# Expert phase: precomputed hidden blocks of experts 2 and 3 activated in place and fed straight to the output matmuls, with the waits of `outputs` and `gelus` rearranged; scratch of `parts` moved from PSUM to SBUF

A Trainium2 kernel in raw Bass, reviewed for correctness before it was run.

## The reference

~~~python
import numpy as np
import jax
import jax.numpy as jnp
def _softmax(x, axis=-1):
    return jax.nn.softmax(x, axis=axis)
def _gelu(x):
    return jax.nn.gelu(x, approximate=True)
def _silu(x):
    return jax.nn.silu(x)
def _sigmoid(x):
    return jax.nn.sigmoid(x)
def _layernorm(x, axis=-1, eps=1e-05):
    m = jnp.mean(x, axis=axis, keepdims=True)
    v = jnp.var(x, axis=axis, keepdims=True)
    return (x - m) / jnp.sqrt(v + eps)
def _scatter_add(tgt, idx, src, axis=0):
    return tgt.at[idx].add(src)
def _segment_sum(src, seg, n):
    return jax.ops.segment_sum(src, seg, n)
kernel_name = 'mk_adaln_d1_jaxref_r8_f686fd'
def setup_inputs(seed: int=0):
    np.random.seed(seed)
    _w = jnp.asarray
    def _L0_attn_setup():
        import jax, jax.numpy as jnp
        import numpy as np
        D_MODEL = 128
        D_STATE = 128
        HEAD_DIM = 64
        EXPAND = 2
        K = 4
        N_GROUPS = 1
        D_INNER = EXPAND * D_MODEL
        N_HEADS = D_INNER // HEAD_DIM
        D_PROJ = 2 * D_INNER + 2 * N_GROUPS * D_STATE + N_HEADS
        EPS = 1e-06
        def _rmsnorm(x, w):
            return x * jax.lax.rsqrt(jnp.mean(x * x, axis=-1, keepdims=True) + EPS) * w
        key = jax.random.key(seed)
        ks = jax.random.split(key, 8)
        B, L = (2, 256)
        x = jax.random.normal(ks[0], (B, L, D_MODEL), jnp.float32)
        norm_w = jnp.ones((D_MODEL,), jnp.float32)
        in_proj_w = jax.random.normal(ks[1], (D_PROJ, D_MODEL), jnp.float32) / np.sqrt(D_MODEL).astype(np.float32)
        conv_w = jax.random.normal(ks[2], (D_INNER, K), jnp.float32) / np.sqrt(K).astype(np.float32)
        conv_b = jnp.zeros((D_INNER,), jnp.float32)
        A_log = jnp.log(jax.random.uniform(ks[3], (N_HEADS,), jnp.float32) * 15.0 + 1.0)
        D = jnp.ones((N_HEADS,), jnp.float32)
        dt_bias = jnp.log(jax.random.uniform(ks[4], (N_HEADS,), jnp.float32) * 0.099 + 0.001)
        out_proj_w = jax.random.normal(ks[5], (D_MODEL, D_INNER), jnp.float32) / np.sqrt(D_INNER).astype(np.float32)
        return dict(x=x, norm_w=norm_w, in_proj_w=in_proj_w, conv_w=conv_w, conv_b=conv_b, A_log=A_log, D=D, dt_bias=dt_bias, out_proj_w=out_proj_w)
    _L0_attn_in = _L0_attn_setup()
    def _L0_ffn_setup():
        import jax, jax.numpy as jnp
        import numpy as np
        B, SEQ, DIM = (2, 512, 128)
        E, S = (8, 64)
        HID = 4 * DIM
        SCALE = DIM ** 0.5
        def rmsnorm(x, gamma):
            n = jnp.linalg.norm(x, axis=-1, keepdims=True)
            return x / jnp.maximum(n, 1e-12) * SCALE * gamma
        key = jax.random.key(seed)
        ks = jax.random.split(key, 4)
        w_init = lambda k, shape: jax.random.normal(k, shape, dtype=jnp.float32) * 0.02
        return {'x': jax.random.normal(ks[0], (B, SEQ, DIM), dtype=jnp.float32), 'norm_gamma': jnp.ones((DIM,), jnp.float32), 'slot_norm_gamma': jnp.ones((DIM,), jnp.float32), 'slot_embeds': jax.random.normal(ks[1], (E, S, DIM), dtype=jnp.float32), 'w1': w_init(ks[2], (E, DIM, HID)), 'b1': jnp.zeros((E, HID), jnp.float32), 'w2': w_init(ks[3], (E, HID, DIM)), 'b2': jnp.zeros((E, DIM), jnp.float32)}
    _L0_ffn_in = _L0_ffn_setup()
    _L0_c = _w((lambda *s: np.random.randn(*s).astype(np.float32) * 0.05)(8, 128))
    _L0_wmod = _w((lambda *s: np.random.randn(*s).astype(np.float32) * 0.05)(128, 6 * 128) * 128 ** (-0.5))
    _d = {'L0_attn_x': _L0_attn_in['x'], 'L0_attn_norm_w': _L0_attn_in['norm_w'], 'L0_attn_in_proj_w': _L0_attn_in['in_proj_w'], 'L0_attn_conv_w': _L0_attn_in['conv_w'], 'L0_attn_conv_b': _L0_attn_in['conv_b'], 'L0_attn_A_log': _L0_attn_in['A_log'], 'L0_attn_D': _L0_attn_in['D'], 'L0_attn_dt_bias': _L0_attn_in['dt_bias'], 'L0_attn_out_proj_w': _L0_attn_in['out_proj_w'], 'L0_ffn_norm_gamma': _L0_ffn_in['norm_gamma'], 'L0_ffn_slot_norm_gamma': _L0_ffn_in['slot_norm_gamma'], 'L0_ffn_slot_embeds': _L0_ffn_in['slot_embeds'], 'L0_ffn_w1': _L0_ffn_in['w1'], 'L0_ffn_b1': _L0_ffn_in['b1'], 'L0_ffn_w2': _L0_ffn_in['w2'], 'L0_ffn_b2': _L0_ffn_in['b2'], 'L0_c': _L0_c, 'L0_wmod': _L0_wmod}
    _x0 = _d['L0_attn_x']
    _d['L0_attn_x'] = jax.random.normal(jax.random.fold_in(jax.random.key(seed), 1), (8, 256, 128), dtype=_x0.dtype)
    del _x0
    return _d
def reference(L0_attn_x, L0_attn_norm_w, L0_attn_in_proj_w, L0_attn_conv_w, L0_attn_conv_b, L0_attn_A_log, L0_attn_D, L0_attn_dt_bias, L0_attn_out_proj_w, L0_ffn_norm_gamma, L0_ffn_slot_norm_gamma, L0_ffn_slot_embeds, L0_ffn_w1, L0_ffn_b1, L0_ffn_w2, L0_ffn_b2, L0_c, L0_wmod):
    def _L0_attn_ref(x, norm_w, in_proj_w, conv_w, conv_b, A_log, D, dt_bias, out_proj_w):
        import jax, jax.numpy as jnp
        import numpy as np
        D_MODEL = 128
        D_STATE = 128
        HEAD_DIM = 64
        EXPAND = 2
        K = 4
        N_GROUPS = 1
        D_INNER = EXPAND * D_MODEL
        N_HEADS = D_INNER // HEAD_DIM
        D_PROJ = 2 * D_INNER + 2 * N_GROUPS * D_STATE + N_HEADS
        EPS = 1e-06
        def _rmsnorm(x, w):
            return x * jax.lax.rsqrt(jnp.mean(x * x, axis=-1, keepdims=True) + EPS) * w
        batch, L, _ = x.shape
        residual = x
        xn = _rmsnorm(x, norm_w)
        proj = jnp.einsum('bld,pd->blp', xn, in_proj_w)
        i = 0
        z = proj[:, :, i:i + D_INNER]
        i += D_INNER
        x_ssm = proj[:, :, i:i + D_INNER]
        i += D_INNER
        bc = N_GROUPS * D_STATE
        Bm = proj[:, :, i:i + bc].reshape(batch, L, N_GROUPS, D_STATE)
        i += bc
        Cm = proj[:, :, i:i + bc].reshape(batch, L, N_GROUPS, D_STATE)
        i += bc
        dt_raw = proj[:, :, i:i + N_HEADS]
        xp = jnp.pad(x_ssm, ((0, 0), (K - 1, 0), (0, 0)))
        x_conv = conv_b
        for k in range(K):
            x_conv = x_conv + xp[:, k:k + L, :] * conv_w[:, k]
        x_conv = jax.nn.silu(x_conv)
        xh = x_conv.reshape(batch, L, N_HEADS, HEAD_DIM)
        dt = jax.nn.softplus(dt_raw + dt_bias)
        dA = jnp.exp(-jnp.exp(A_log) * dt)
        dtx = dt[..., None] * xh
        gidx = jnp.arange(N_HEADS) // (N_HEADS // N_GROUPS)
        Bg = Bm[:, :, gidx, :]
        Cg = Cm[:, :, gidx, :]
        def step(h, inp):
            dA_t, dtx_t, B_t, C_t = inp
            h = h * dA_t[:, :, None, None] + dtx_t[..., None] * B_t[:, :, None, :]
            y_t = jnp.einsum('bhpn,bhn->bhp', h, C_t)
            return (h, y_t)
        h0 = jnp.zeros((batch, N_HEADS, HEAD_DIM, D_STATE), jnp.float32)
        xs = (jnp.swapaxes(dA, 0, 1), jnp.swapaxes(dtx, 0, 1), jnp.swapaxes(Bg, 0, 1), jnp.swapaxes(Cg, 0, 1))
        _, ys = jax.lax.scan(step, h0, xs)
        y = jnp.swapaxes(ys, 0, 1) + D[None, None, :, None] * xh
        y = y.reshape(batch, L, D_INNER) * jax.nn.silu(z)
        return residual + jnp.einsum('bli,di->bld', y, out_proj_w)
    def _L0_ffn_ref(x, norm_gamma, slot_norm_gamma, slot_embeds, w1, b1, w2, b2):
        import jax, jax.numpy as jnp
        import numpy as np
        B, SEQ, DIM = (2, 512, 128)
        E, S = (8, 64)
        HID = 4 * DIM
        SCALE = DIM ** 0.5
        def rmsnorm(x, gamma):
            n = jnp.linalg.norm(x, axis=-1, keepdims=True)
            return x / jnp.maximum(n, 1e-12) * SCALE * gamma
        xn = rmsnorm(x, norm_gamma)
        sn = rmsnorm(slot_embeds, slot_norm_gamma)
        logits = jnp.einsum('bnd,esd->bnes', xn, sn)
        dispatch = jax.nn.softmax(logits, axis=1)
        b, n, e, s = logits.shape
        combine = jax.nn.softmax(logits.reshape(b, n, e * s), axis=-1)
        slots = jnp.einsum('bnd,bnes->besd', xn, dispatch)
        h = jnp.einsum('besd,edh->besh', slots, w1) + b1[None, :, None, :]
        h = jax.nn.gelu(h, approximate=False)
        eo = jnp.einsum('besh,ehd->besd', h, w2) + b2[None, :, None, :]
        eo = eo.reshape(b, e * s, DIM)
        out = jnp.einsum('bmd,bnm->bnd', eo, combine)
        return out
    x = L0_attn_x
    mod = (_silu(L0_c) @ L0_wmod).reshape(L0_c.shape[0], 6, 1, -1)
    sa, ca, ga, sb, cb, gb = (mod[:, 0], mod[:, 1], mod[:, 2], mod[:, 3], mod[:, 4], mod[:, 5])
    ga = (2 * (ga >= 0) - 1) * jnp.maximum(jnp.abs(ga), 0.25)
    gb = (2 * (gb >= 0) - 1) * jnp.maximum(jnp.abs(gb), 0.25)
    h = _layernorm(x, axis=-1) * (1 + ca) + sa
    x = x + ga * _L0_attn_ref(h, L0_attn_norm_w, L0_attn_in_proj_w, L0_attn_conv_w, L0_attn_conv_b, L0_attn_A_log, L0_attn_D, L0_attn_dt_bias, L0_attn_out_proj_w)
    h = _layernorm(x, axis=-1) * (1 + cb) + sb
    x = x + gb * _L0_ffn_ref(h, L0_ffn_norm_gamma, L0_ffn_slot_norm_gamma, L0_ffn_slot_embeds, L0_ffn_w1, L0_ffn_b1, L0_ffn_w2, L0_ffn_b2)
    return x
_drawn_inputs = setup_inputs
def setup_inputs(seed=0):
    import zlib
    import numpy as np
    out = dict(_drawn_inputs(seed))
    spreads = {'L0_attn_norm_w': (1.0, 0.2),
     'L0_attn_conv_b': (0.0, 0.282),
     'L0_attn_D': (1.0, 0.6),
     'L0_ffn_norm_gamma': (1.0, 0.6),
     'L0_ffn_slot_norm_gamma': (1.0, 0.6),
     'L0_ffn_b1': (0.0, 0.8),
     'L0_ffn_b2': (0.0, 0.381)}
    factors = {'L0_ffn_w1': 4.969, 'L0_ffn_w2': 4.505}
    for name, (base, spread) in spreads.items():
        noise = np.random.default_rng([zlib.crc32(name.encode()), seed]).standard_normal(out[name].shape)
        drawn = base * np.exp(spread * noise) if base else spread * noise
        out[name] = jnp.asarray(drawn.astype(out[name].dtype))
    for name, factor in factors.items():
        out[name] = (out[name] * factor).astype(out[name].dtype)
    return out
~~~

## The kernel before

This version passed the check below.

Parts that the change does not touch are left out, as marked.

~~~python
import concourse.bass as bass
from concourse import mybir
from contextlib import ExitStack
def kernel_body(
    nc: bass.Bass,
    x: bass.AP,
    norm_w: bass.AP,
    in_proj_w: bass.AP,
    conv_w: bass.AP,
    conv_b: bass.AP,
    A_log: bass.AP,
    D: bass.AP,
    dt_bias: bass.AP,
    out_proj_w: bass.AP,
    norm_gamma: bass.AP,
    slot_norm_gamma: bass.AP,
    slot_embeds: bass.AP,
    w1: bass.AP,
    b1: bass.AP,
    w2: bass.AP,
    b2: bass.AP,
    c: bass.AP,
    wmod: bass.AP,
    out: bass.AP,
):
    fp32, bf16, fp16 = mybir.dt.float32, mybir.dt.bfloat16, mybir.dt.float16
    ALU = mybir.AluOpType
    ACT = mybir.ActivationFunctionType
    AX = mybir.AxisListType
    B, L, DM = x.shape
    H = A_log.shape[0]
    DI = out_proj_w.shape[1]
    HD = DI // H
    TAPS = conv_w.shape[1]
    E, S, _ = slot_embeds.shape
    HID = w1.shape[2]
    P = 128
    CT = DI // P
    NT = L // P
    SL = E * S
    MT = SL // P
    HC = HID // P
    BP = 2
    TP = BP * NT
    W = BP * L
    LN_EPS, RMS_EPS, NORM_FLOOR = 1e-5, 1e-6, 1e-12
    ROWS = in_proj_w.shape[0]
    ROW_BLOCKS = ROWS // P
    Z0, X0, B0, C0 = 0, DI, 2 * DI, 2 * DI + P
    DT0 = 2 * DI + 2 * P
    ATANH = [1.0, 0.3333333366026371, 0.19999853165964765, 0.14296178997154504, 0.10853287900394966,
             0.1161216461223146]
    PART_ROW = 32
    ctx = ExitStack()
    with ctx:
        def sb(name, shape, dt=fp32):
            return ctx.enter_context(nc.sbuf_tensor(name, shape, dt))
        per_pass = {}
        def sem(name, count=1):
            per_pass[name] = count
            return name, [ctx.enter_context(nc.semaphore(f"{name}_{j}")) for j in range(2)]
        def wait(eng, s, j, it, k=None):
            name, sems = s
            n = per_pass[name]
            eng.wait_ge(sems[j], it * n + (n if k is None else k))
        def wait_before(eng, s, j, it):
            name, sems = s
# ... lines 68 to 100 left out
        RCB = RB2 + E
        RNW = RCB + CT
        RG, RSG = RNW + 1, RNW + 2
        VR = RSG + 1
# ... lines 105 to 131 left out
        BT = two("BT", [P, W])
        CTr = two("CTr", [P, W])
        dv = two("dv", [P, 8, TP * H])
        Q = two("Q", [P, TP, P], bf16)
# ... lines 136 to 149 left out
        bank = [ctx.enter_context(nc.psum_tensor(f"bank{i}", [P, 512], fp32)) for i in range(8)]
        s_c, s_vec, s_wmod, s_wmod_b, s_w, s_dt, s_wo, s_se, s_small = [
            ctx.enter_context(nc.semaphore(n))
            for n in ("s_c", "s_vec", "s_wmod", "s_wmod_b", "s_w", "s_dt", "s_wo", "s_se", "s_small")]
        s_pool = ctx.enter_context(nc.semaphore("s_pool"))
        s_pe0 = ctx.enter_context(nc.semaphore("s_pe0"))
        s_dve0 = ctx.enter_context(nc.semaphore("s_dve0"))
        s_act0 = ctx.enter_context(nc.semaphore("s_act0"))
        s_ready = ctx.enter_context(nc.semaphore("s_ready"))
        s_mod = ctx.enter_context(nc.semaphore("s_mod"))
        s_eo_ones = ctx.enter_context(nc.semaphore("s_eo_ones"))
# ... lines 161 to 215 left out
        STEPS = {"norm1": 2, "rest": 18}
# ... lines 217 to 223 left out
        AHEAD, AHEAD_B = 2, B // 2
# ... lines 225 to 233 left out
        s_rows_bc = ctx.enter_context(nc.semaphore("s_rows_bc"))
        eo_sum = ctx.enter_context(nc.semaphore("eo_sum"))
        eo_ps = ctx.enter_context(nc.semaphore("eo_ps"))
        eo_done = ctx.enter_context(nc.semaphore("eo_done"))
# ... lines 238 to 240 left out
        rden_done = ctx.enter_context(nc.semaphore("rden_done"))
        rden = two("rden", [P, NT])
        mod_dram = nc.dram_tensor("mod_dram", (B, 6 * P), fp32, kind="Internal").ap()
        PASSES = B // (2 * BP)
        EARLY = B - BP
# ... lines 246 to 248 left out
        N_VEC, N_SMALL = 16 * 6, 16 * (3 + H)
        POOL_IDENT, POOL_IDENT_B, POOL_ALL = 2, 12, 16
        POOL_SE = POOL_ALL + 2
        PE_C, PE_MOD, PE_W, PE_VEC, PE_ROWS, PE_WO, PE_SE = 1, (2, 5), 3, 4, 6, 7, 8
        DVE_C, DVE_CS, DVE_VEC, DVE_G, DVE_ROWS, DVE_GATED = 1, 3, 4, 5, 6, 10
        ACT_TANH = 1
        ACT_WIN = ACT_TANH + 2
        ACT_SE = ACT_WIN + MT
        ACT_SE_UNIT = ACT_SE + 1
        ACT_SMALL = ACT_SE_UNIT + 1
        ACT_WO = ACT_SMALL + 1
        ACT_SN = ACT_WO + 1
        ACT_RSM = ACT_SN + 1
# ... lines 262 to 270 left out
        def of_batch(bi):
            return slice(bi * NT, (bi + 1) * NT)
        def tile_cols(t, n=P):
            return slice(t * n, t * n + n)
        block = ctx.enter_context(nc.Block())
        @block.sync
        def _(sp):
# ... lines 278 to 333 left out
            for j in range(2):
                wait(sp, xnT_ps, j, PASSES - 1)
                sp.dma_start(w1_ahead[j], w1[AHEAD + j:AHEAD + j + 1, :, :].rearrange("o d h -> d (o h)")
                             ).then_inc(w1_ahead_in[1][j], 16)
            for j in range(2):
# ... lines 339 to 348 left out
            for it in range(E // 2 - 1):
                for j in range(2):
                    wait(sp, hid_ps, j, it)
                    load_w1(j, it + 1)
                sp.wait_ge(eo_ps, 2 * (it + 1))
# ... lines 354 to 364 left out
        def _(pool):
# ... lines 366 to 387 left out
            def slot_roots():
# ... lines 389 to 391 left out
                nc.gpsimd.tensor_tensor(se_r[:, :], se_r[:, :], neg_half[:, 0:MT], ALU.pow).then_inc(s_pool, 1)
            def inverse_root(kind, done, at, ready, src, k, tiles):
                def visit(j, it):
                    wait(pool, done, j, it, k)
                    nc.gpsimd.tensor_scalar(root[j][:, tiles], src(j)[:, tiles],
                                            (LN_EPS, RMS_EPS, NORM_FLOOR ** 2 / DM)[kind], None,
                                            ALU.max if kind == 2 else ALU.add).then_inc(pool_own[1][j], 1)
                    wait(pool, pool_own, j, it, at)
                    nc.gpsimd.tensor_tensor(root[j][:, tiles], root[j][:, tiles], neg_half[:, tiles], ALU.pow
                                            ).then_inc(ready[1][j], 1)
# ... lines 402 to 427 left out
            def softplus(j, it):
                d = dv[j]
                wait(pool, nabs_done, j, it)
                nc.gpsimd.tensor_scalar(d[:, VV, :], d[:, VV, :], 0.0, None, ALU.max).then_inc(pool_own[1][j], 1)
# ... lines 432 to 436 left out
                nc.gpsimd.tensor_tensor(d[:, U4, :], d[:, U2, :], d[:, U2, :], ALU.mult)
                for k, to in ((0, DTH), (2, EDT), (4, PP)):
                    q = nc.gpsimd.tensor_scalar(d[:, to, :], d[:, U2, :], 2.0 * ATANH[k + 1], 2.0 * ATANH[k],
                                                ALU.mult, ALU.add)
                q.then_inc(pool_own[1][j], 1)
                wait(pool, pool_own, j, it, POOL_DT + 4)
                nc.gpsimd.tensor_tensor(d[:, PP, :], d[:, PP, :], d[:, U4, :], ALU.mult).then_inc(pool_own[1][j], 1)
                wait(pool, pool_own, j, it, POOL_DT + 5)
                nc.gpsimd.tensor_tensor(d[:, PP, :], d[:, PP, :], d[:, EDT, :], ALU.add).then_inc(pool_own[1][j], 1)
                wait(pool, pool_own, j, it, POOL_DT + 6)
                nc.gpsimd.tensor_tensor(d[:, PP, :], d[:, PP, :], d[:, U4, :], ALU.mult).then_inc(pool_own[1][j], 1)
                wait(pool, pool_own, j, it, POOL_DT + 7)
                nc.gpsimd.tensor_tensor(d[:, PP, :], d[:, PP, :], d[:, DTH, :], ALU.add).then_inc(pool_own[1][j], 1)
                wait(pool, pool_own, j, it, POOL_DT + 8)
                nc.gpsimd.tensor_tensor(d[:, PP, :], d[:, PP, :], d[:, U, :], ALU.mult).then_inc(pool_own[1][j], 1)
                wait(pool, pool_own, j, it, POOL_DT + 9)
                nc.gpsimd.tensor_tensor(d[:, DTH, :], d[:, PP, :], d[:, VV, :], ALU.add).then_inc(pool_own[1][j], 1)
                if it == 0:
                    pool.wait_ge(s_act0, ACT_SMALL)
# ... lines 456 to 470 left out
        def _(pe):
# ... lines 472 to 490 left out
            for n in range(ROW_BLOCKS):
                q = nc.tensor.transpose(bank[1 + n // 4][:, tile_cols(n % 4)], w_nat[:, n, :], ident[:, :])
            pe.wait_ge(s_dt, 16)
            nc.tensor.transpose(bank[2][:, 2 * P:2 * P + H], dt_nat[:, :], ident[0:H, 0:H]).then_inc(s_pe0, 1)
# ... lines 495 to 503 left out
            def t_wo():
                pe.wait_ge(s_dve0, DVE_ROWS)
                pe.wait_ge(s_wo, 16)
                for k in range(CT):
                    q = nc.tensor.transpose(bank[7][:, tile_cols(k)], wo_nat[:, tile_cols(k)], ident[:, :])
                q.then_inc(s_pe0, 1)
            def t_slot_embeds():
                pe.wait_ge(s_act0, ACT_SE_UNIT)
                for m in range(MT):
                    q = nc.tensor.transpose(bank[4][:, tile_cols(m)], se_nat[:, m, :], ident[:, :])
                q.then_inc(s_pe0, 1)
            pe.wait_ge(s_pool, POOL_ALL)
            def t_xn(j, it):
                wait(pe, xn_done, j, it)
                wait_before(pe, comb_done, j, it)
                if j == 1 and it == 0:
                    pe.wait_ge(s_act0, ACT_WO)
                for t in range(TP):
                    q = nc.tensor.transpose(bank[4 * j + 3][:, tile_cols(t)], xntok[j][:, t, 0:P], ident[:, :])
                q.then_inc(xnT_ps[1][j], 1)
            def t_xn2(bi):
# ... lines 525 to 531 left out
            def project1(j, it):
# ... lines 533 to 536 left out
                for t in range(TP):
                    q = mm(b3[:, t * H:(t + 1) * H], xnT[j][:, tile_cols(t)], winT[:, DT0:ROWS])
                q.then_inc(proj_ps[1][j], 1)
                wait_before(pe, slots_done, j, it)
# ... lines 541 to 560 left out
            def running_sums(j, it):
                wait(pe, w_done, j, it)
                wait(pe, silu_done, j, it, 1)
                o = bank[4 * j + 2]
                mm(o[:, 0:TP * H], causal[:, :], dv[j][:, WD, :], stop=False)
                w4 = dv[j][:, WD, :].rearrange("p (b n h) -> p b n h", b=BP, n=NT)
                o4 = o[:, 0:TP * H].rearrange("p (b n h) -> p b n h", b=BP, n=NT)
                mm(o4[:, :, 1, :], ones_sq[:, :], w4[:, :, 0, :], start=False).then_inc(cum_ps[1][j], 1)
            def part_rows(j, it):
                wait(pe, parts_done, j, it)
                o = bank[4 * j + 2][:, :].bitcast(bf16)
                for t in range(TP):
                    q = nc.tensor.transpose(o[:, tile_cols(t)], Q[j][:, t, :], ident_b[:, :])
                q.then_inc(parts_ps[1][j], 1)
            def t_xh(j, it):
                for bi in range(BP):
                    wait(pe, g_done, j, it, bi + 1)
                    wait(pe, silu_done, j, it, 4)
                    for n in range(NT):
                        for k in range(CT):
                            t = bi * NT + n
                            q = nc.tensor.transpose(bank[4 * j + bi][:, tile_cols(n * CT + k)],
                                                    xhT[j][:, k, tile_cols(t)], ident[:, :])
                    q.then_inc(xht_ps[1][j], 1)
            def segment(f):
                def visit(j, it):
# ... lines 587 to 595 left out
                    if g < 2:
                        mm(o[:, :], ksm[j][:, bi * L:bi * L + P],
                           rsm[j][:, 2 * g:2 * g + 2, bi * L:(bi + 1) * L], stop=False)
                        mm(o[:, :].rearrange("p (h t) -> p h t", h=2)[:, :, 0:P], ident_b[:, :],
                           future[:, :].unsqueeze(1).broadcast_to((P, 2, P)), start=False).then_inc(seg_ps[1][j], 1)
                    else:
                        mm(o[:, :], ksm[j][:, bi * L + P:bi * L + L],
                           rsm[j][:, :, bi * L + P:(bi + 1) * L], stop=False)
# ... lines 604 to 606 left out
            def y_of(bi):
                def visit(j, it):
# ... lines 609 to 616 left out
                    for g in range(NT):
                        for h in range(H):
                            o = bank[4 * j + bi][(h % 2) * HD:(h % 2 + 1) * HD, (h // 2) * L:(h // 2 + 1) * L]
                            if g == 0:
                                s = seg_m[j][:, h // 2, (h % 2) * L:(h % 2 + 1) * L]
                            else:
                                o, s = o[:, P:L], seg_m[j][:, 2, tile_cols(h)]
                            q = nc.tensor.matmul(o, dtx[j][:, bi * NT + g, h * HD:(h + 1) * HD], s, start=False,
                                                 stop=g == NT - 1, skip_group_check=True)
                    q.then_inc(y_ps[1][j], 1)
                return visit
            def project_out(bi):
                def visit(j, it):
                    wait(pe, yg_done, j, it, bi + 1)
                    wait(pe, basis_done, j, it)
                    for n in range(NT):
                        t = bi * NT + n
                        for k in range(CT):
                            q = mm(bank[4 * j + bi][:, tile_cols(n)], xhT[j][:, k, tile_cols(t)], wo_gated[j][:, bi, k, :],
                                   start=k == 0, stop=k == CT - 1)
                    q.then_inc(o_ps[1][j], 1)
# ... lines 638 to 642 left out
            def logits(bi):
                def visit(j, it):
                    wait(pe, xn2T_done, j, it, bi + 1)
                    if bi:
                        wait(pe, comb_done, j, it, 2)
                    else:
                        wait(pe, seg_done, j, it)
                        if it == PASSES - 1:
                            wait(pe, pre_done, j, 0)
                    for n in range(NT):
                        mm(by_token(j, bi, n)[:, :], xn2T[j][:, tile_cols(bi * NT + n)],
                           snT[:, :]).then_inc(lt_ps[1][j], 1)
                return visit
            def t_logits(bi):
                def visit(j, it):
                    if bi:
                        wait(pe, slotsT_done, j, it, bi)
                    else:
                        wait(pe, xn2T_done, j, it, 2)
                    wait(pe, lt_done, j, it, 2 * bi + 2)
                    for m in range(MT):
                        o = by_slot(j, bi, m // 2)
                        for n in range(NT):
                            at = (m % 2) * L + n * P
                            q = nc.tensor.matmul(o[:, at:at + P], lt_sb[j][:, n, tile_cols(m)], ident[:, :],
                                                 is_transpose=True, start=at == 0, stop=at == 512 - P,
                                                 skip_group_check=True)
                        if m % 2:
                            q.then_inc(ls_ps[1][j], 1)
                return visit
            def shifts(bi):
                def visit(j, it):
                    wait(pe, rshift_done, j, it, bi + 1)
                    wait(pe, cshift_done, j, it, bi + 1)
                    for n in range(NT):
                        for m in range(MT):
                            q = nc.tensor.matmul(by_token(j, bi, n)[:, tile_cols(m)],
                                                 cshift[j][:, m:m + 1].broadcast_to((P, P)), neg_ident[:, :],
                                                 start=False, stop=True, skip_group_check=True)
                        q.then_inc(shift_ps[1][j], 1)
                    for m2 in range(2):
                        for n in range(NT):
                            q = nc.tensor.matmul(by_slot(j, bi, m2)[:, :].rearrange("p (m t) -> p m t", m=2)[:, :, tile_cols(n)],
                                                 rshift[j][:, n:n + 1].broadcast_to((P, P)),
                                                 neg_ident[:, :].unsqueeze(1).broadcast_to((P, 2, P)),
# ... lines 688 to 690 left out
            def fill_slots(bi):
                def visit(j, it):
                    wait(pe, disp_done, j, it, 2 * bi + 2)
                    for m in range(MT):
                        o = by_token(j, bi, m // 2)[:, (m % 2) * (P + 1):(m % 2 + 1) * (P + 1)]
                        for n in range(NT):
                            q = mm(o, e_disp[j][:, n, tile_cols(m)], xn2tok[j][:, bi * NT + n, :],
                                   start=n == 0, stop=n == NT - 1)
                        if m % 2:
                            q.then_inc(slots_ps[1][j], 1)
                return visit
            def t_slots(bi):
                def visit(j, it):
                    wait(pe, slots_done, j, it, bi + 1)
                    wait(pe, comb_done, j, it, 2 * bi + 2)
                    for m in range(MT):
                        q = nc.tensor.transpose(bank[4 * j + 2][:, tile_cols(m)], slots[j][:, m, :], ident[:, :])
                    q.then_inc(slotsT_ps[1][j], 1)
                return visit
# ... lines 710 to 722 left out
            def ahead_hidden(j):
                def visit():
# ... lines 725 to 727 left out
                    wait(pe, w1_ahead_in, j, 0)
                    for k in range(HC):
                        q = mm(bank[4 * j + 2 + k // 2][:, tile_cols(k % 2, AHEAD_B * S)], w1_ahead[j][:, tile_cols(k)],
                               slotsT[:, AHEAD + j, 0:AHEAD_B, :].rearrange("p b s -> p (b s)"))
                        if k % 2:
                            q.then_inc(pre_ps[1][j], 1)
                return visit
            def early_hidden():
                wait(pe, slotsT_done, 0, PASSES - 1)
                wait(pe, slotsT_done, 1, 0)
                wait(pe, w1_in, 0, 0)
                for k in range(HC):
                    nc.tensor.matmul(bank[k][:, 0:EARLY * S], w1_sb[0][:, tile_cols(k)],
                                     slotsT[:, 0, 0:EARLY, :].rearrange("p b s -> p (b s)"),
                                     start=True, stop=False, skip_group_check=True)
            pipeline(pe, visits, once=[(0, lambda: first_mods(1)), (1, mod_products), (3, t_wo), (5, t_slot_embeds),
                                       (100.5, ahead_hidden(0)), (104.5, ahead_hidden(1)), (124, early_hidden)])
            for j in range(2):
                wait(pe, slotsT_done, j, PASSES - 1)
            def hidden(it):
                for j in range(2):
                    wait(pe, w1_in, j, it)
                    e = it * 2 + j
                    b0 = EARLY if e == 0 else AHEAD_B if e in (AHEAD, AHEAD + 1) else 0
                    for k in range(HC):
                        if j == 0:
                            wait_before(pe, gelu_done, 1, it)
                        else:
                            wait(pe, gelu_done, 0, it, k + 1)
                        nc.tensor.matmul(bank[k][:, b0 * S:], w1_sb[j][:, tile_cols(k)],
                                         slotsT[:, it * 2 + j, b0:, :].rearrange("p b s -> p (b s)"),
                                         start=e > 0, stop=True, skip_group_check=True).then_inc(hid_ps[1][j], 1)
            def outputs(it):
                if it >= 2:
                    pe.wait_ge(eo_done, 2 * (it - 1))
                for g in range(2):
                    o = bank[4 + 2 * (it % 2) + g]
                    for k in range(HC):
                        if g == 0:
                            for j in range(2):
                                wait(pe, w2_in, j, it)
                                wait(pe, gelu_done, j, it, k + 1)
                        for b in range(4):
                            for j in range(2):
                                at = (4 * g + b) * S
                                q = nc.tensor.matmul(o[j * S:(j + 1) * S, tile_cols(b)],
                                                     act_h[j][k // 2][:, k % 2, at:at + S], w2_sb[j][:, k, :],
                                                     start=k == 0 and b == 0, stop=k == HC - 1,
                                                     skip_group_check=True)
                    q.then_inc(eo_ps, 1)
            for it in range(E // 2):
                hidden(it)
                outputs(it)
            def combine(b):
                j, it = b % 2, b // 2
                for n in range(NT):
                    for m in range(MT):
                        q = mm(bank[2 * j + n][:, 0:P + 1], combT[:, b, m, tile_cols(n)], eo[:, b, m, :],
                               start=m == 0, stop=m == MT - 1)
                    q.then_inc(comb_out_ps[1][j], 1)
            pe.wait_ge(s_eo_ones, 1)
            for b in range(B):
                if b % 4 == 0:
                    pe.wait_ge(eo_done, E - 1 + b // 4)
                wait_before(pe, y_out, b % 2, b // 2)
                combine(b)
        @block.scalar
        def _(act):
            A = nc.scalar.activation
            act.dma_start(wmod_sb[:, 0:2 * P], wmod[:, 0:2 * P]).then_inc(s_wmod, 16)
            nc.scalar.preload_act_table(ACT.Exp)
            act.wait_ge(s_dve0, DVE_C)
            A(cs_t[:, :], cT[:, :], ACT.Tanh, scale=0.5).then_inc(s_act0, 1)
            act.dma_start(dt_nat[:, :], in_proj_w[DT0:ROWS, :]).then_inc(s_dt, 16)
            vecs = [
                (RB1, E * HC, b1.rearrange("e (c p) -> (e c) p", p=P)),
                (RB2, E, b2),
                (RCB, CT, conv_b.rearrange("(c p) -> c p", p=P)),
                (RNW, 1, norm_w.rearrange("(o p) -> o p", o=1)),
                (RG, 1, norm_gamma.rearrange("(o p) -> o p", o=1)),
# ... lines 808 to 821 left out
            def scale_win():
                act.wait_ge(s_dve0, DVE_VEC)
                act.wait_ge(s_pe0, PE_W)
                w = vecT[:, RNW:RNW + 1]
                A(winT[:, 0:512], bank[1][:, :], ACT.Identity, scale=w).then_inc(s_act0, 1)
                A(winT[:, 512:ROWS], bank[2][:, 0:ROWS - 512], ACT.Identity, scale=w).then_inc(s_act0, 1)
# ... lines 828 to 869 left out
            def first_tap(j, it):
                for k in range(CT):
                    wait(act, proj_ps, j, it, k + 2)
                    A(xcT[j][:, k, :], bank[4 * j + k][:, :], ACT.Identity, bias=vecT[:, RCB + k:RCB + k + 1],
                      scale=convw[:, k, TAPS - 1:TAPS]).then_inc(xbc_done[1][j], 1)
                wait(act, proj_ps, j, it, 4)
                A(BT[j][:, :], bank[4 * j + 2][:, :], ACT.Copy).then_inc(xbc_done[1][j], 1)
            def exp_dt(j, it):
                wait(act, nabs_done, j, it)
                A(dv[j][:, EDT, :], dv[j][:, NABS, :], ACT.Exp).then_inc(edt_done[1][j], 1)
            def copy_c(j, it):
                wait(act, proj_ps, j, it, 5)
# ... lines 882 to 919 left out
                        wait(act, shift_ps, j, it, 4 * bi + NT + m2 + 1)
                        A(combT[:, mods(j, it, bi), 2 * m2:2 * m2 + 2, :].rearrange("p b m t -> p (b m t)"),
                          bank[4 * j + (0, 2)[bi] + m2][:, :], ACT.Exp).then_inc(comb_done[1][j], 1)
                return visit
            def copy_slotsT(bi):
                def visit(j, it):
                    wait(act, slotsT_ps, j, it, bi + 1)
                    A(slotsT[:, :, mods(j, it, bi), :].rearrange("p e b s -> p e (b s)"),
                      bank[4 * j + 2][:, :].rearrange("p (e s) -> p e s", e=E),
                      ACT.Identity, scale=vecT[:, RG:RG + 1]).then_inc(slotsT_done[1][j], 1)
                return visit
            def copy_ahead(j):
                def visit():
                    for n in range(HC // 2):
                        wait(act, pre_ps, j, 0, n + 1)
                        if j == 0:
                            wait(act, basis_done, n, PASSES - 1)
                        A(pre[j][n], bank[4 * j + 2 + n][:, :], ACT.Copy).then_inc(pre_done[1][j], 1)
                return visit
            visits = [((0, 6, 53, 56), mean_squares1), ((3, 12, 61, 65), copy_xnT), ((7, 14, 63, 68), exp_dt),
                      ((8, 15, 64, 69), first_tap), ((9, 17, 66, 73), copy_c), ((16, 22, 70, 76), silu_z(0)),
                      ((18, 24, 71, 78), silu_z(1)), ((19, 25, 72, 79), silu_x(0)), ((20, 26, 74, 80), silu_x(1)),
                      ((21, 29, 75, 83), copy_scores), ((23, 31, 77, 85), copy_parts), ((27, 33, 81, 87), decay(0)),
                      ((28, 34, 82, 88), decay(1)), ((30, 35, 84, 89), decay(2)), ((32, 38, 86, 92), decay(3)),
                      ((36, 39, 90, 93), decay(4)), ((37, 40, 91, 94), decay(5)),
                      ((41, 42, 95, 98), mean_squares2(0)), ((43, 47, 96, 101), mean_squares2(1)),
                      ((44, 48, 97, 102), copy_xn2T(0)), ((45, 49, 99, 103), copy_logits(0)),
                      ((46, 50, 100, 104), copy_xn2T(1)), ((51, 52, 105, 106), exps(0)),
                      ((54, 57, 107, 109), copy_logits(1)), ((55, 58, 108, 110), copy_slotsT(0)),
                      ((59, 60, 111, 112), exps(1)), ((62, 67, 113, 114), copy_slotsT(1))]
            pipeline(act, visits, once=[(1, scale_win), (2, slot_squares), (4, unit_slots), (5, small_rows),
                                        (10, copy_wo), (11, copy_sn), (13, lambda: rsm_rows(1).then_inc(s_act0, 1)),
                                        (97.5, copy_ahead(0)), (101.5, copy_ahead(1))])
            def gelus(it):
                for j in range(2):
                    e = it * 2 + j
                    b1_of = [vecT[:, RB1 + e * HC + k:RB1 + e * HC + k + 1] for k in range(HC)]
                    for k in range(HC):
                        o, at = act_h[j][k // 2][:, k % 2, :], 0
                        if it:
                            act.wait_ge(eo_ps, 2 * it)
                        if e in (AHEAD, AHEAD + 1):
                            at = AHEAD_B * S
                            A(o[:, 0:at], pre[j][k // 2][:, tile_cols(k % 2, at)], ACT.Gelu, bias=b1_of[k])
                        wait(act, hid_ps, j, it, k + 1)
                        A(o[:, at:], bank[k][:, at:], ACT.Gelu, bias=b1_of[k]).then_inc(gelu_done[1][j], 1)
            for it in range(E // 2):
                gelus(it)
        @block.vector
        def _(dve):
            V = nc.vector
            n0 = [0]
            def step0(q):
                n0[0] += 1
                q.then_inc(s_dve0, 1)
                dve.wait_ge(s_dve0, n0[0])
            dve.wait_ge(s_pe0, PE_C)
            step0(V.tensor_copy(cT[:, :], bank[0][:, P:P + B]))
            assert n0[0] == DVE_C
            dve.wait_ge(s_act0, ACT_TANH)
            step0(V.scalar_tensor_tensor(cs[:, :], cs_t[:, :], 1.0, cT[:, :], ALU.add, ALU.mult))
            step0(V.tensor_scalar(cs[:, :], cs[:, :], 0.5, None, ALU.mult))
            assert n0[0] == DVE_CS
            done = [{own_norm1[0]: 0, own_rest[0]: 0} for _ in range(2)]
            def step(j, it, q, own=own_rest):
                name, sems = own
                done[j][name] = done[j][name] % per_pass[name] + 1
                q.then_inc(sems[j], 1)
                wait(dve, own, j, it, done[j][name])
            def x1_tile(j, it, t, n=1):
                return x1tok[:, bass.ds(it * 2 * TP + (j * TP + t), n), :]
            def layer_input(layer, j, it, t):
                if layer == 0:
                    return xin[j][:, t, :]
                return x1_tile(j, it, t).rearrange("p t d -> p (t d)")
            def statistics_of(j, it, layer, tiles, own, done_signal):
                for t in tiles:
                    q = V.bn_stats(bst[j][:, t, :], layer_input(layer, j, it, t))
                step(j, it, q, own)
                for t in tiles:
                    q = V.bn_aggr(mv[j][:, t, :], bst[j][:, t, :])
                q.then_inc(done_signal[1][j], 1)
# ... lines 1002 to 1011 left out
            def vectors():
                dve.wait_ge(s_pe0, PE_VEC)
                step0(V.tensor_copy(vecT[:, :], bank[0][:, 0:VR]))
                assert n0[0] == DVE_VEC
                step0(V.tensor_tensor(g_all[:, :], vecT[:, RG:RG + 1], vecT[:, RSG:RSG + 1], ALU.mult))
                assert n0[0] == DVE_G
            def gate_of(g, sg):
# ... lines 1019 to 1034 left out
            def mod_of(j, it, bi, m):
                if it == 0 and m < 2:
                    return bank[5 + j][:, (2 * bi + m) * P:(2 * bi + m + 1) * P]
                return mods_bc[j][:, bi, m, :]
# ... lines 1039 to 1050 left out
            def centre1(j, it):
                if it:
                    wait(dve, mods_in, j, it)
                else:
                    dve.wait_ge(s_pe0, PE_MOD[j])
                wait(dve, var_done, j, it)
# ... lines 1057 to 1076 left out
            def dt_in(j, it):
                wait(dve, proj_ps, j, it, 1)
                d = dv[j]
                step(j, it, V.tensor_tensor(d[:, VV, :].rearrange("p (t h) -> p t h", h=H),
                                            bank[4 * j + 3][:, 0:TP * H].rearrange("p (t h) -> p t h", h=H),
# ... lines 1082 to 1084 left out
            def softplus_steps(j, it):
                wait(dve, edt_done, j, it)
                d = dv[j]
                yield V.tensor_scalar(d[:, U, :], d[:, EDT, :], 2.0, None, ALU.add)
                V.reciprocal(d[:, U, :], d[:, U, :]).then_inc(rec_done[1][j], 1)
            def conv_steps(j, it):
                for k in range(CT):
                    wait(dve, xbc_done, j, it, k + 1)
                    acc = xcT[j][:, k, :].rearrange("p (b t) -> p b t", b=BP)
                    src = bank[4 * j + k][:, :].rearrange("p (b t) -> p b t", b=BP)
                    for back in range(1, TAPS):
                        q = V.scalar_tensor_tensor(acc[:, :, back:L], src[:, :, 0:L - back],
                                                   convw[:, k, TAPS - 1 - back:TAPS - back],
                                                   acc[:, :, back:L], ALU.mult, ALU.add)
                        if back < TAPS - 1:
                            yield q
                    q.then_inc(conv_done[1][j], 1)
                    yield None
            def conv_and_softplus(j, it):
                name, sems = own_rest
                chains, last = [conv_steps(j, it), softplus_steps(j, it)], [0, 0]
                while any(chains):
                    for n in range(2):
                        if chains[n] is None:
                            continue
                        if last[n]:
                            wait(dve, own_rest, j, it, last[n])
                        last[n] = 0
                        try:
                            q = next(chains[n])
                        except StopIteration:
                            chains[n] = None
                            continue
                        if q is not None:
                            done[j][name] = done[j][name] % per_pass[name] + 1
                            last[n] = done[j][name]
                            q.then_inc(sems[j], 1)
            def parts(j, it):
                wait(dve, cum_ps, j, it)
                cum = bank[4 * j + 2][:, 0:TP * H].rearrange("p (t h) -> p t h", h=H)
                r = bank[4 * j + 2][:, TP * H:2 * TP * H].rearrange("p (t h) -> p t h", h=H)
                def part(i):
                    return Q[j][:, :, PART_ROW + i * H:PART_ROW + (i + 1) * H]
                step(j, it, V.tensor_copy(part(0), cum))
                step(j, it, V.tensor_tensor(r, cum, part(0), ALU.subtract))
                step(j, it, V.tensor_copy(part(1), r))
                step(j, it, V.tensor_tensor(r, r, part(1), ALU.subtract))
                V.tensor_copy(part(2), r).then_inc(parts_done[1][j], 1)
            def dt_times_x(j, it):
                for bi in range(BP):
                    wait(dve, xht_ps, j, it, bi + 1)
                    V.tensor_tensor(
                        dtx[j][:, bi * NT:(bi + 1) * NT, :].rearrange("p t (h d) -> p (t h) d", h=H),
                        bank[4 * j + bi][:, :].rearrange("p (g d) -> p g d", d=HD),
                        dv[j][:, DTH, bi * NT * H:(bi + 1) * NT * H].unsqueeze(2).broadcast_to((P, NT * H, HD)),
                        ALU.mult).then_inc(dtx_done[1][j], 1)
            def weigh(f):
                def visit(j, it):
                    bi, g = divmod(f, 3)
                    wait(dve, seg_done, j, it, f + 1)
                    if f >= 3:
                        wait(dve, y_ps, j, it, 1)
                    if g < 2:
                        n, s = 2, gm[j][:, bi, 0:2, :].rearrange("p n t -> p (n t)")
                    else:
                        n, s = H, gm[j][:, bi, 2, :]
                    w = 512 // n
                    V.tensor_tensor(seg_m[j][:, g, :].rearrange("p (h t) -> p h t", h=n),
                                    seg_e[j][:, g, :].rearrange("p (h t) -> p h t", h=n),
                                    s.unsqueeze(1).broadcast_to((P, n, w)), ALU.mult).then_inc(m_done[1][j], 1)
                return visit
            def gate(bi):
                def visit(j, it):
                    wait(dve, y_ps, j, it, bi + 1)
# ... lines 1159 to 1229 left out
_INS = ["L0_attn_x", "L0_attn_norm_w", "L0_attn_in_proj_w", "L0_attn_conv_w", "L0_attn_conv_b", "L0_attn_A_log",
        "L0_attn_D", "L0_attn_dt_bias", "L0_attn_out_proj_w", "L0_ffn_norm_gamma", "L0_ffn_slot_norm_gamma",
        "L0_ffn_slot_embeds", "L0_ffn_w1", "L0_ffn_b1", "L0_ffn_w2", "L0_ffn_b2", "L0_c", "L0_wmod"]
def kernel(**inputs):
# ... lines 1234 to 1239 left out
    for name in _INS:
        a = _np.ascontiguousarray(inputs[name])
        arrays[f"in_{name}_dram"] = a
        args.append(nc.dram_tensor(f"in_{name}_dram", a.shape, _mybir.dt.from_np(a.dtype), kind="ExternalInput").ap())
    shape = inputs["L0_attn_x"].shape
    args.append(nc.dram_tensor("out_0_dram", shape, _mybir.dt.float32, kind="ExternalOutput").ap())
# ... lines 1246 to 1249 left out
~~~

## The change

The hidden activations of experts 2 and 3 for the first half of the batch are already parked in `pre`. The change applies their GELU in place right after the first expert pair, through `gelus_ahead`, and lets the first output group of trip 1 read `pre` directly. That group then depends on `pre_done` rather than on the second pair's GELUs, so TensorE can start it while ScalarE still works on the later half. Separately, `parts` keeps its fp32 remainder in the free `PP` row of `dv` instead of in the PSUM bank.

~~~diff
--- before.py
+++ after.py
@@ -761,18 +761,29 @@
                 if it >= 2:
                     pe.wait_ge(eo_done, 2 * (it - 1))
                 for g in range(2):
                     o = bank[4 + 2 * (it % 2) + g]
+                    ahead = it == AHEAD // 2 and g == 0
                     for k in range(HC):
                         if g == 0:
                             for j in range(2):
                                 wait(pe, w2_in, j, it)
+                                if ahead:
+                                    wait(pe, pre_done, j, 0, HC // 2 + k + 1)
+                                else:
+                                    wait(pe, gelu_done, j, it, k + 1)
+                        elif ahead:
+                            for j in range(2):
                                 wait(pe, gelu_done, j, it, k + 1)
                         for b in range(4):
                             for j in range(2):
                                 at = (4 * g + b) * S
+                                if ahead:
+                                    h = pre[j][k // 2][:, k % 2 * AHEAD_B * S + at:k % 2 * AHEAD_B * S + at + S]
+                                else:
+                                    h = act_h[j][k // 2][:, k % 2, at:at + S]
                                 q = nc.tensor.matmul(o[j * S:(j + 1) * S, tile_cols(b)],
-                                                     act_h[j][k // 2][:, k % 2, at:at + S], w2_sb[j][:, k, :],
+                                                     h, w2_sb[j][:, k, :],
                                                      start=k == 0 and b == 0, stop=k == HC - 1,
                                                      skip_group_check=True)
                     q.then_inc(eo_ps, 1)
             for it in range(E // 2):
@@ -949,23 +960,30 @@
                       ((59, 60, 111, 112), exps(1)), ((62, 67, 113, 114), copy_slotsT(1))]
             pipeline(act, visits, once=[(1, scale_win), (2, slot_squares), (4, unit_slots), (5, small_rows),
                                         (10, copy_wo), (11, copy_sn), (13, lambda: rsm_rows(1).then_inc(s_act0, 1)),
                                         (97.5, copy_ahead(0)), (101.5, copy_ahead(1))])
+            def b1_of(e, k):
+                return vecT[:, RB1 + e * HC + k:RB1 + e * HC + k + 1]
+            def gelus_ahead():
+                for j in range(2):
+                    for k in range(HC):
+                        h = pre[j][k // 2][:, tile_cols(k % 2, AHEAD_B * S)]
+                        wait(act, pre_done, j, 0, k // 2 + 1)
+                        A(h, h, ACT.Gelu, bias=b1_of(AHEAD + j, k)).then_inc(pre_done[1][j], 1)
             def gelus(it):
                 for j in range(2):
                     e = it * 2 + j
-                    b1_of = [vecT[:, RB1 + e * HC + k:RB1 + e * HC + k + 1] for k in range(HC)]
+                    at = AHEAD_B * S if e in (AHEAD, AHEAD + 1) else 0
                     for k in range(HC):
-                        o, at = act_h[j][k // 2][:, k % 2, :], 0
+                        wait(act, hid_ps, j, it, k + 1)
                         if it:
                             act.wait_ge(eo_ps, 2 * it)
-                        if e in (AHEAD, AHEAD + 1):
-                            at = AHEAD_B * S
-                            A(o[:, 0:at], pre[j][k // 2][:, tile_cols(k % 2, at)], ACT.Gelu, bias=b1_of[k])
-                        wait(act, hid_ps, j, it, k + 1)
-                        A(o[:, at:], bank[k][:, at:], ACT.Gelu, bias=b1_of[k]).then_inc(gelu_done[1][j], 1)
+                        A(act_h[j][k // 2][:, k % 2, at:], bank[k][:, at:], ACT.Gelu, bias=b1_of(e, k)
+                          ).then_inc(gelu_done[1][j], 1)
             for it in range(E // 2):
                 gelus(it)
+                if it == 0:
+                    gelus_ahead()
         @block.vector
         def _(dve):
             V = nc.vector
             n0 = [0]
@@ -1121,9 +1139,9 @@
                             q.then_inc(sems[j], 1)
             def parts(j, it):
                 wait(dve, cum_ps, j, it)
                 cum = bank[4 * j + 2][:, 0:TP * H].rearrange("p (t h) -> p t h", h=H)
-                r = bank[4 * j + 2][:, TP * H:2 * TP * H].rearrange("p (t h) -> p t h", h=H)
+                r = dv[j][:, PP, :].rearrange("p (t h) -> p t h", h=H)
                 def part(i):
                     return Q[j][:, :, PART_ROW + i * H:PART_ROW + (i + 1) * H]
                 step(j, it, V.tensor_copy(part(0), cum))
                 step(j, it, V.tensor_tensor(r, cum, part(0), ALU.subtract))
~~~

## The check

The check is the build for the chip, then a run in the instruction-level simulator with its race detector on. The run must end, and the outputs must be finite and agree with the reference within bounds. The ways it can end:

A. it passes
B. a data race: two accesses to the same memory (SBUF, PSUM or DRAM) that nothing orders, a PSUM bank conflict among them
C. a semaphore race: a wait that different increments can meet, or an increment or clear that is not ordered with a wait and can change what the wait sees
D. deadlock or hang: instructions wait on each other for ever, whether the build finds the cycle, the simulator stops, or the run times out
E. NaN or inf turns up in an output or on the way
F. wrong values: finite, but they differ from the reference by more than the check allows
G. a read of memory that was never written or still holds another tile's data, or an access out of bounds
H. the build refuses the kernel: no space, an operand or instruction that the hardware rules do not allow, or a check of the builder such as low-precision accumulation
I. the chip stops the program with an error

## The review, before the run

Constants: B = 8, S = 64, HC = 4, E = 8, AHEAD = 2, AHEAD_B = 4. `outputs` therefore runs for it = 0..3, and the special trip is it = 1 (experts 2 and 3).

**act_h, written by ScalarE and read by TensorE (least trust).** Before the change, group g = 0 waited for `gelu_done` of both j at every k, and g = 1 inherited that wait by program order. Now g = 0 of trip 1 waits only for `pre_done`, so g = 1 must wait for itself. The code meant for this is `elif ahead: ... wait(pe, gelu_done, j, it, k + 1)`.

The flag, however, is `ahead = it == AHEAD // 2 and g == 0`. The `elif` is reached only when g = 1, where `ahead` is always False. The branch is dead, and g = 1 of trip 1 emits no wait at all.

The next question is whether some other wait covers the reads.
- `act_h[0]`: `hidden(1)` with j = 1 does `wait(pe, gelu_done, 0, it, k + 1)`, reaching 4 + 4 = 8. All four GELUs of expert 2 are therefore ordered before `outputs(1)`.
- - `act_h[1]`: in trip 1 the only wait on `gelu_done[1]` is `wait_before(pe, gelu_done, 1, it)` in `hidden(1)`, which stands at the previous trip's count, 4. The trip-1 GELUs of expert 3 raise it from 4 to 8, and TensorE first asks for 8 in `hidden(2)`, after `outputs(1)`.
- `pre_done[1]` >= 6 is reached in `gelus_ahead`, which runs before `gelus(1)`, so it says nothing about those GELUs.
- `w2_in` for trip 1 concerns a weight load and does not depend on `gelus(1)`.

So the g = 1 matmuls read `act_h[1][k // 2][:, k % 2, at:at + S]` for at = 256..448. ScalarE writes the same columns with `A(act_h[j][k // 2][:, k % 2, at:], bank[k][:, at:], ACT.Gelu, ...)`. Nothing orders the write before the read. The Trainium skill's "Trainium Architecture — The Big Picture" says engines run in parallel and are ordered only through semaphores.

The 32 matmuls of g = 0 may give ScalarE enough time in practice, so the numbers could come out right. The columns hold trip-0 data, so a lost race would give finite stale values rather than NaN. The missing order remains and is what a race detector reports.

**pre.** `copy_ahead` adds 2 per j and `gelus_ahead` adds 4, making 6. TensorE waits for 2 + k + 1 = 3..6, which matches. ScalarE's own waits of 1 and 2 are met by the earlier copies on the same in-order engine. The older wait in `logits` has no explicit count; the two copies come first on that engine. Safe on the visible lines.

**Indices.** `k % 2 * AHEAD_B * S + at` with at = 0..192 stays inside each 256-column half and matches `tile_cols(k % 2, 256)`. Safe. The dtype and storage of `pre` are in omitted lines, so a small risk remains there.

**act_h reuse.** `gelus(it)` waits for `eo_ps` >= 2·it before overwriting, which covers both output groups of the previous trip. Safe.

**Deadlock.** ScalarE runs `gelus(0)`, `gelus_ahead`, `gelus(1)`. `outputs(1)` needs `gelus_ahead`, which needs only earlier work. Swapping the `hid_ps` and `eo_ps` waits adds no cycle, because `outputs(0)` precedes `hidden(1)` on TensorE. Safe.

**Output banks.** Trip 1 uses banks 6 and 7, with the same start and stop flags as before. The ScalarE copies out of these banks precede `gelus(0)`. Safe.

**parts scratch.** Pool's last visible read of `PP` is the add into `DTH`. Then come `w_done`, `running_sums` and `cum_ps`, for which `parts` waits. Pool writes `PP` in the next pass after that pass's `nabs_done`, a later VectorE signal; the chain through `parts_done` and `seg_done` also closes before it. Shape and fp32 dtype fit. Possible aliasing of `dv` rows is not visible.

**Numerics.** The same GELU with the same bias is applied to the same fp32 sums. Safe.

Chances: A 4%, B 88%, C 2%, D 1%, E 1%, F 2%, G 1%, H 1%, I 0%.

Forecast: B.

## The result

The version failed with a data race.

~~~text
RaceCondition: Single-core race (core 0)
READ(xcT0) without proper synchronization with prior op WRITE(xcT0) which is Activation instruction #223, but this READ is only synchronized with Activation instructions through #222.
Prior Instruction I-2180 : ACT Activation wait:S[eo_ps]>=2 out=[dt.float32@xcT0_set+256:[[1024, 128], [1, 256]]] in=[dt.float32@bank0_set+256:[[512, 128], [1, 256]], dt.float32@vecT_set+12:[[45, 128], [1, 1]], 1, 0] func=ActivationFunctionType.Gelu  update:S[gelu_done_1]++1
Current Instruction I-1442 :  PE Matmult out=[dt.float32@bank7_set+32768:[[512, 64], [1, 128]]] in=[dt.float32@w2_sb1_set:[[512, 128], [1, 128]], dt.float32@xcT0_set+256:[[1024, 128], [1, 64]]] start_tensor_calc=True stop_tensor_calc=False tile_size=(128, 64) tile_position=(0, 64) 
~~~

## The repair

A later version passed the same check. Against the failing version:

~~~diff
--- before.py
+++ after.py
@@ -758,27 +758,24 @@
                                          slotsT[:, it * 2 + j, b0:, :].rearrange("p b s -> p (b s)"),
                                          start=e > 0, stop=True, skip_group_check=True).then_inc(hid_ps[1][j], 1)
             def outputs(it):
                 if it >= 2:
                     pe.wait_ge(eo_done, 2 * (it - 1))
                 for g in range(2):
                     o = bank[4 + 2 * (it % 2) + g]
                     ahead = it == AHEAD // 2 and g == 0
                     for k in range(HC):
-                        if g == 0:
-                            for j in range(2):
+                        for j in range(2):
+                            if g == 0:
                                 wait(pe, w2_in, j, it)
-                                if ahead:
-                                    wait(pe, pre_done, j, 0, HC // 2 + k + 1)
-                                else:
-                                    wait(pe, gelu_done, j, it, k + 1)
-                        elif ahead:
-                            for j in range(2):
+                            if ahead:
+                                wait(pe, pre_done, j, 0, HC // 2 + k + 1)
+                            elif g == 0 or it == AHEAD // 2:
                                 wait(pe, gelu_done, j, it, k + 1)
                         for b in range(4):
                             for j in range(2):
                                 at = (4 * g + b) * S
                                 if ahead:
                                     h = pre[j][k // 2][:, k % 2 * AHEAD_B * S + at:k % 2 * AHEAD_B * S + at + S]
                                 else:
                                     h = act_h[j][k // 2][:, k % 2, at:at + S]
                                 q = nc.tensor.matmul(o[j * S:(j + 1) * S, tile_cols(b)],
~~~

## Why

The fault is a dead branch in `outputs`. The flag is set by `ahead = it == AHEAD // 2 and g == 0`, so it can be True only when g is 0. The wait meant for the second group sits under `elif ahead:`, which follows `if g == 0:` and so is reached only when g is 1. There `ahead` is always False. The line `wait(pe, gelu_done, j, it, k + 1)` inside that branch is never emitted.

Before the change group 1 needed no wait of its own. Group 0 waited for `gelu_done` of both j at every k, and group 1 followed it on the same engine. The change replaces that wait, in trip 1, by `wait(pe, pre_done, j, 0, HC // 2 + k + 1)`. Its count is made up by `copy_ahead` and `gelus_ahead`, and ScalarE runs both before `gelus(1)`. So in trip 1 group 1 inherits nothing about `gelus(1)` from group 0.

The tool message can be counted out.

- **The write.** It waits for `eo_ps` >= 2, which is `act.wait_ge(eo_ps, 2 * it)` with it = 1. It increments `gelu_done_1`, so j = 1 and e = 3. Its input is `bank0` from column 256, so k = 0 and the start is `AHEAD_B * S` = 4 · 64 = 256. The bias at `vecT_set+12` fits e · HC + k = 12 if `RB1` is 0.
- **The read.** Its output is `bank7`, and 4 + 2 · (it % 2) + g = 7 gives an odd it and g = 1. Tile position (0, 64) gives j = 1. `w2_sb1_set` at offset 0 gives k = 0, and `start_tensor_calc=True` gives k = 0 and b = 0. The input column is (4 · 1 + 0) · 64 = 256. An odd it means 1 or 3. By it = 3, `hidden(2)` and `hidden(3)` have already waited for this write, so it = 1.

Both name `xcT0`, so that buffer holds this part of `act_h[1]`. The line that makes it so is left out.

The message says the read is synchronised only through Activation #222, while the write is #223. That fits the code. `hidden(1)` waits for `gelu_done` of j = 0 up to 8, the last GELU of expert 2. The next GELU on ScalarE is the first of expert 3. For j = 1, `hidden(1)` asks only for the previous trip's count, and `hidden(2)` comes after `outputs(1)`.

The repair removes the fault with one condition: `elif g == 0 or it == AHEAD // 2:`. In trip 1 with g = 1, `ahead` is False and the second half is True. TensorE then waits for `gelu_done` of both j at 4 + k + 1 before the matmuls of that k. The increment is attached to the GELU that writes the block, so this orders the write before the read. It is a cure, not a way to quiet the checker. For j = 0 the wait is redundant, since `hidden(1)` already covers it.

Swapping the order of `for j in range(2):` and `if g == 0:` only lets both groups reach the condition. For g = 0 the waits and their order are as before.

The repair does not touch the in-place GELU on `pre`, the `pre_done` counts, the reordered waits in `gelus`, or the `PP` scratch in `parts`. The later version passed with all of them, so none of them caused this failure.

The message reports one pair. By the code, the other blocks of `act_h[1]` read in that group lacked the wait as well, but no message shows them. Whether any output value came out wrong in the failing run is not shown.

## On a chip

It could do harm on a chip: the Trainium skill's "Trainium Architecture — The Big Picture" says engines run in parallel and are ordered only through semaphores, so TensorE could read `act_h[1]` columns that still hold trip 0's activations or are half rewritten. The results would then be wrong but finite. How often ScalarE would lose that race behind the 32 matmuls of the first group is not run.

## The review in hindsight

The review was right on the letter, the place and the mechanism. The deciding step was to evaluate the flag under its own guard: "The `elif` is reached only when g = 1, where `ahead` is always False." Finding a branch dead does not yet prove a race, and the review went on to ask what else could order the reads.

It separated the two buffers. For `act_h[0]` it found the cover in `hidden(1)`, up to a count of 8. For `act_h[1]` it found only the previous trip's count, with 8 first requested in `hidden(2)`. The message confirms that split: synchronisation ends at Activation #222, and the unordered write is #223, which increments `gelu_done_1`.

The review also saw that a lost race would leave finite, stale data. That speaks against E. F got little weight because the detector reports the missing order whatever the values are, and the review did not rely on timing to call the kernel correct. The places it closed as safe, among them `pre`, the `parts` scratch and the wait order in `gelus`, are unchanged in the version that passed.

## What to carry to other kernels

When a change weakens a wait in one iteration of a loop, list the later iterations that relied on it through program order, and show the wait that each now has. Evaluate every new guard with concrete loop values: a flag that requires `g == 0` cannot hold in the branch for g = 1. When several buffers shared the old wait, check each separately, because another wait may still cover one and leave its twin open, as with `act_h[0]` and `act_h[1]` here.
